# A change to a kernel

A Trainium2 kernel in Tile. Each change is traced through the code before it is run; then its result is given, and at the end why.

## The inputs

The reference program's inputs, by name, type and shape:

~~~text
x: float32 [16, 1024, 32, 32]
L0_conv_w_conv1: float32 [256, 1024]
L0_conv_bn1_s: float32 [256]
L0_conv_bn1_b: float32 [256]
L0_conv_wq: float32 [256, 256]
L0_conv_bnq_s: float32 [256]
L0_conv_bnq_b: float32 [256]
L0_conv_wk: float32 [256, 256]
L0_conv_bnk_s: float32 [256]
L0_conv_bnk_b: float32 [256]
L0_conv_wv: float32 [256, 256]
L0_conv_bnv_s: float32 [256]
L0_conv_bnv_b: float32 [256]
L0_conv_pos_h: float32 [256, 3, 1]
L0_conv_pos_w: float32 [256, 1, 3]
L0_conv_bnatt_s: float32 [256]
L0_conv_bnatt_b: float32 [256]
L0_conv_w_conv3: float32 [1024, 256]
L0_conv_bn3_s: float32 [1024]
L0_conv_bn3_b: float32 [1024]
L1_conv_w1: float32 [256, 1024, 1, 1]
L1_conv_w2: float32 [256, 256, 3, 3]
L1_conv_w3: float32 [1024, 256, 1, 1]
L1_conv_g1: float32 [256]
L1_conv_b1: float32 [256]
L1_conv_m1: float32 [256]
L1_conv_v1: float32 [256]
L1_conv_g2: float32 [256]
L1_conv_b2: float32 [256]
L1_conv_m2: float32 [256]
L1_conv_v2: float32 [256]
L1_conv_g3: float32 [1024]
L1_conv_b3: float32 [1024]
L1_conv_m3: float32 [1024]
L1_conv_v3: float32 [1024]
~~~

## The kernel

This version passes the check below.

~~~python
from contextlib import ExitStack
import concourse.bass as bass
import concourse.tile as tile
from concourse import mybir
from concourse._compat import with_exitstack
from concourse.ap import AP
F32 = mybir.dt.float32
AF = mybir.ActivationFunctionType
ALU = mybir.AluOpType
AX = mybir.AxisListType
P = 128
B, C, H, W = 16, 1024, 32, 32
HW = H * W
WID = 256
NC = C // P
NW = WID // P
HALF = HW // 2
HROWS = H // 2
KK = 9
HEAD_DIM = 8
EPS = 1e-5
RELU = AF.Relu
XSTREAM = 4
NJ = 4
JROWS = H // NJ
JPIX = JROWS * W
PW = W + 2
HALO = (JROWS + 2) * PW
NPOS = 4
G = P // HEAD_DIM
NH = NW * G
NU = 4
NT = H // 2
TILES = NT * NT
_PARAMS = [
    ("L0_conv_bn1_s", NW), ("L0_conv_bn1_b", NW),
    ("L0_conv_bnq_s", NW), ("L0_conv_bnq_b", NW),
    ("L0_conv_bnk_s", NW), ("L0_conv_bnk_b", NW),
    ("L0_conv_bnv_s", NW), ("L0_conv_bnv_b", NW),
    ("L0_conv_bnatt_s", NW), ("L0_conv_bnatt_b", NW),
    ("L0_conv_bn3_s", NC), ("L0_conv_bn3_b", NC),
    ("L1_conv_g1", NW), ("L1_conv_g2", NW), ("L1_conv_g3", NC),
    ("L1_conv_b1", NW), ("L1_conv_b2", NW), ("L1_conv_b3", NC),
    ("L1_conv_m1", NW), ("L1_conv_m2", NW), ("L1_conv_m3", NC),
    ("L1_conv_v1", NW), ("L1_conv_v2", NW), ("L1_conv_v3", NC),
    ("L0_conv_pos_h", 3 * NW), ("L0_conv_pos_w", 3 * NW),
]
_COL = {}
_NPAR = 0
for _n, _k in _PARAMS:
    _COL[_n] = _NPAR
    _NPAR += _k
_NBN = NW + NW + NC
@with_exitstack
def sa_bottleneck_kernel(ctx: ExitStack, tc: tile.TileContext, x, w1t, wqkvt, w3t, u1t, u2t, u3t, params, out):
    nc = tc.nc
    ctx.enter_context(tc.manual_schedule())
    const = ctx.enter_context(tc.tile_pool(name="const", bufs=1))
    wpool = ctx.enter_context(tc.tile_pool(name="wpool", bufs=3))
    xpool = ctx.enter_context(tc.tile_pool(name="xpool", bufs=XSTREAM))
    rpool = ctx.enter_context(tc.tile_pool(name="rpool", bufs=NC))
    hpool = ctx.enter_context(tc.tile_pool(name="hpool", bufs=3))
    apool = ctx.enter_context(tc.tile_pool(name="apool", bufs=1))
    ppool = ctx.enter_context(tc.tile_pool(name="ppool", bufs=4))
    zpool = ctx.enter_context(tc.tile_pool(name="zpool", bufs=1))
    psum = ctx.enter_context(tc.tile_pool(name="psum", bufs=4, space=bass.MemoryType.PSUM))
    dram = ctx.enter_context(tc.tile_pool(name="dram", bufs=1, space=bass.MemoryType.DRAM))
    xs, xr = {}, {}
    def load_x(b, c):
        if b < B:
            t = xpool.tile([P, HW], F32, tag="x", name=f"x_{b}_{c}")
            nc.gpsimd.dma_start(t, x[b, c * P : (c + 1) * P, :])
            xs[b, c] = t
    def load_residual(b, c):
        if b < B:
            t = rpool.tile([P, HW], F32, tag="r", name=f"r_{b}_{c}")
            nc.gpsimd.dma_start(t, x[b, c * P : (c + 1) * P, :])
            xr[b, c] = t
    par = const.tile([P, _NPAR], F32, tag="par", name="par")
    nc.scalar.dma_start(par, params)
    uw = dram.tile([NU, P, NW, NU, WID], F32, tag="uw", name="uw")
    ws = dram.tile([2, P, NW, C], F32, tag="ws", name="ws")
    queue, ready = [], []
    def fetch(name, b):
        t = wpool.tile([P, 2048], F32, tag="w", name=f"{name}_{b}")
        if name[0] == "U":
            i = int(name[1])
            nc.sync.dma_start(t, uw[i].rearrange("p m j o -> p (m j o)"))
            ready.append((name, b, t.rearrange("p (m j o) -> p m j o", m=NW, j=NU)))
            return
        if name in ("w3", "u3"):
            nc.sync.dma_start(t, ws[name == "u3"].rearrange("p n o -> p (n o)"))
            ready.append((name, b, t.rearrange("p (n o) -> p n o", n=NW)))
            return
        src, n = {"w1": (w1t, WID), "wqkv": (wqkvt, 3 * WID), "u1": (u1t, WID)}[name]
        chunks = src.shape[0] // P
        view = t[:, : chunks * n].rearrange("p (c n) -> p c n", n=n)
        nc.sync.dma_start(view, src.rearrange("(c p) n -> p c n", p=P))
        ready.append((name, b, view))
    def more_weights():
        if queue:
            fetch(*queue.pop(0))
    def take(name, b):
        at, of, t = ready.pop(0)
        assert (at, of) == (name, b), (at, of, name, b)
        return t
    def col(name, j, n=1):
        return par[:, _COL[name] + j : _COL[name] + j + n]
    def bn_block(name):
        return par[:, _COL[name] : _COL[name] + _NBN]
    bn_inv = const.tile([P, _NBN], F32, tag="bn_inv", name="bn_inv")
    bn_sh = const.tile([P, _NBN], F32, tag="bn_sh", name="bn_sh")
    bn_a = const.tile([P, _NBN], F32, tag="bn_a", name="bn_a")
    bn_r = const.tile([P, _NBN], F32, tag="bn_r", name="bn_r")
    bn_t = const.tile([P, _NBN], F32, tag="bn_t", name="bn_t")
    nc.vector.tensor_scalar(bn_a, bn_block("L1_conv_v1"), EPS, None, ALU.add)
    nc.scalar.activation(bn_r, bn_a, AF.Sqrt)
    nc.vector.reciprocal(bn_t, bn_r)
    nc.vector.tensor_mul(bn_t, bn_t, bn_a)
    nc.vector.tensor_add(bn_t, bn_t, bn_r)
    nc.vector.tensor_scalar(bn_t, bn_t, 0.5, None, ALU.mult)
    nc.vector.reciprocal(bn_r, bn_t)
    nc.vector.tensor_mul(bn_inv, bn_r, bn_block("L1_conv_g1"))
    nc.vector.tensor_mul(bn_t, bn_inv, bn_block("L1_conv_m1"))
    nc.vector.tensor_sub(bn_sh, bn_block("L1_conv_b1"), bn_t)
    members = const.tile([P, G], F32, tag="members", name="members")
    nc.gpsimd.memset(members, 1.0)
    for base, sign in ((0, 1), (HEAD_DIM - 1, -1)):
        nc.gpsimd.affine_select(
            out=members,
            in_=members,
            compare_op=ALU.is_ge,
            fill=0.0,
            base=base,
            pattern=[[-sign * HEAD_DIM, G]],
            channel_multiplier=sign,
        )
    offsets = const.tile([P, NW, NPOS], F32, tag="offsets", name="offsets")
    pos = const.tile([P, NW, G, NPOS], F32, tag="pos", name="pos")
    for n in range(NW):
        for half, name in enumerate(("L0_conv_pos_h", "L0_conv_pos_w")):
            nc.vector.tensor_tensor(
                offsets[:, n, 2 * half : 2 * half + 2],
                col(name, 3 * n, 2),
                col(name, 3 * n + 2).to_broadcast([P, 2]),
                ALU.subtract,
            )
        nc.vector.tensor_tensor(
            pos[:, n],
            members.unsqueeze(2).to_broadcast([P, G, NPOS]),
            offsets[:, n].unsqueeze(1).to_broadcast([P, G, NPOS]),
            ALU.mult,
        )
    ones = const.tile([P, P], F32, tag="ones", name="ones")
    nc.gpsimd.memset(ones, 1.0)
    eye = const.tile([P, P], F32, tag="eye", name="eye")
    nc.gpsimd.affine_select(
        out=eye, in_=ones, compare_op=ALU.is_equal, fill=0.0, base=0, pattern=[[-1, P]], channel_multiplier=1
    )
    def scaled_weights(which, src, scale):
        t = ppool.tile([P, NW, C], F32, tag="t", name="scaled")
        nc.scalar.dma_start(t, src.rearrange("(n p) o -> p n o", p=P))
        diag = ppool.tile([P, 2 * HW], F32, tag="t", name="diag")[:, :C]
        nc.vector.tensor_tensor(
            diag.rearrange("p (o m) -> p o m", m=P),
            eye.unsqueeze(1).to_broadcast([P, NC, P]),
            scale.unsqueeze(2).to_broadcast([P, NC, P]),
            ALU.mult,
        )
        row = psum.tile([P, C], F32, tag="ps", name="row")
        for half in range(2):
            nc.tensor.matmul(row[:, halves(half)], ones, diag[:, halves(half)], start=True, stop=True)
        for n in range(NW):
            nc.vector.tensor_tensor(t[:, n, :], t[:, n, :], row, ALU.mult)
        nc.scalar.dma_start(ws[which], t)
    def spread(g, dst, shape):
        s = rpool.tile([P, HW], F32, tag="r", name="s")[:, :shape]
        t = rpool.tile([P, HW], F32, tag="r", name="t")[:, :shape]
        nc.vector.tensor_add(s, g(0), g(2))
        nc.vector.tensor_scalar(t, g(1), 0.5, None, ALU.mult)
        nc.vector.scalar_tensor_tensor(dst(1), s, 0.5, t, ALU.mult, ALU.add)
        nc.vector.scalar_tensor_tensor(dst(2), s, 0.5, t, ALU.mult, ALU.subtract)
    def winograd_weights():
        for m in range(NW):
            g = []
            for i in range(3):
                t = rpool.tile([P, HW], F32, tag="r", name="g")[:, : 3 * WID]
                nc.scalar.dma_start(t, u2t[m * P : (m + 1) * P, i * 3 * WID : (i + 1) * 3 * WID])
                g.append(t)
            mid = [rpool.tile([P, HW], F32, tag="r", name="mid")[:, : 3 * WID] for _ in range(2)]
            spread(lambda i: g[i], lambda i: mid[i - 1], 3 * WID)
            for i, row in enumerate((g[0], mid[0], mid[1], g[2])):
                u = ppool.tile([P, 2 * HW], F32, tag="t", name="u")[:, : NU * WID]
                u = u.rearrange("p (j o) -> p j o", j=NU)
                row = row.rearrange("p (j o) -> p j o", j=3)
                spread(lambda j: row[:, j, :], lambda j: u[:, j, :], WID)
                nc.scalar.activation(u[:, 0, :], row[:, 0, :], AF.Identity)
                nc.scalar.activation(u[:, 3, :], row[:, 2, :], AF.Identity)
                nc.scalar.dma_start(uw[i][:, m], u)
            yield
    pads = []
    for name in ("kp", "vh"):
        t = const.tile([P, NW, H + 2, PW], F32, tag=name, name=name)
        nc.gpsimd.memset(t, 0.0)
        pads.append(t)
    kp, vh = pads
    def inside(t, n):
        return t[:, n, 1 : 1 + H, 1 : 1 + W]
    def rows(ap):
        return ap.rearrange("p (r w) -> p r w", w=W)
    def halves(half):
        return slice(half * HALF, (half + 1) * HALF)
    def reduce_conv(chunk, wt, evict):
        ps = [psum.tile([P, HW], F32, tag="ps", name="ps") for _ in range(NW)]
        for c in range(NC):
            src = chunk(c)
            for n in range(NW):
                for half in range(2):
                    nc.tensor.matmul(
                        ps[n][:, halves(half)],
                        wt[:, c, n * P : (n + 1) * P],
                        src[:, halves(half)],
                        start=(c == 0),
                        stop=(c == NC - 1),
                    )
            if c == NC - 1:
                for n in range(NW):
                    evict(n, ps[n])
                more_weights()
            yield c
    class Expand:
        def __init__(self, b, shift):
            self.b, self.shift, self.ahead = b, shift, []
        def seed(self):
            ps = psum.tile([P, HW], F32, tag="ps", name="ps")
            nc.scalar.activation(ps, xr[self.b, len(self.ahead)], AF.Identity)
            self.ahead.append(ps)
        def chunks(self, wt, src, then):
            for o in range(NC):
                ps = self.ahead[o]
                for half in range(2):
                    for n in range(NW):
                        nc.tensor.matmul(
                            ps[:, halves(half)],
                            wt[:, n, o * P : (o + 1) * P],
                            src[:, n, halves(half)],
                            start=False,
                            stop=(n == NW - 1),
                            skip_group_check=True,
                        )
                (self.seed if o + 2 < NC else then)()
                nc.scalar.activation(xr[self.b, o], ps, RELU, bias=self.shift(o), scale=1.0)
                if o == NC - 1:
                    more_weights()
                yield o
    def nothing():
        pass
    def first_conv(b):
        w1 = take("w1", b)
        h = hpool.tile([P, NW, HW], F32, tag="h", name=f"h_{b}")
        def evict(n, ps):
            nc.scalar.activation(
                h[:, n, :], ps, RELU, bias=col("L0_conv_bn1_b", n), scale=col("L0_conv_bn1_s", n)
            )
        hidden[b] = h
        for c in reduce_conv(lambda c: xs.pop((b, c)), w1, evict):
            c += XSTREAM
            load_x(b + c // NC, c % NC)
            yield c - XSTREAM
    hidden, projected, attended = {}, {}, {}
    def by_quarter(name, width, per):
        t = dram.tile([NJ, NW, P * per // HEAD_DIM, width], F32, tag=name, name=name)
        return t.rearrange("j n c w -> n c j w"), t.rearrange("j n (g d) w -> (j n g) (d w)", d=per)
    def project(b):
        wqkv = take("wqkv", b)
        h = hidden.pop(b)
        def conv(which, n):
            ps = psum.tile([P, HW], F32, tag="ps", name="ps")
            at = which * WID + n * P
            for half in range(2):
                for m in range(NW):
                    nc.tensor.matmul(
                        ps[:, halves(half)],
                        wqkv[:, m, at : at + P],
                        h[:, m, halves(half)],
                        start=(m == 0),
                        stop=(m == NW - 1),
                    )
            return ps
        def norm(dst, src, name, n, func):
            nc.scalar.activation(
                dst, src, func,
                bias=col(f"L0_conv_{name}_b", n), scale=col(f"L0_conv_{name}_s", n),
            )
        def halo(name, which, func, pad):
            t = apool.tile([P, HEAD_DIM, HALO], F32, tag=name, name=f"{name}_{b}")
            moved[name] = t.rearrange("p d (r w) -> p d r w", w=PW)
            room, back = by_quarter(name, HALO, HEAD_DIM)
            for n in range(NW):
                norm(inside(pad, n), rows(conv(which, n)), name, n, func)
                block = pad[:, n]
                nc.sync.dma_start(
                    room[n], AP(block.tensor, block.offset, [block.ap[0], [JROWS * PW, NJ], [1, HALO]])
                )
                if n == NW - 1:
                    nc.gpsimd.dma_start(t.rearrange("p d w -> p (d w)"), back)
                yield name, n
        moved = projected[b] = {}
        yield from halo("bnk", 1, RELU, kp)
        q = ppool.tile([P, NW, HW], F32, tag="t", name=f"q_{b}")
        moved["q"] = apool.tile([P, HEAD_DIM, JPIX], F32, tag="qc", name=f"qc_{b}")
        room, back = by_quarter("q", JPIX, HEAD_DIM)
        for n in range(NW):
            norm(q[:, n, :], conv(0, n), "bnq", n, RELU)
            nc.sync.dma_start(room[n], q[:, n, :].rearrange("p (j w) -> p j w", j=NJ))
            if n == NW - 1:
                nc.gpsimd.dma_start(moved["q"].rearrange("p d w -> p (d w)"), back)
            yield "q", n
        for at in halo("bnv", 2, AF.Identity, vh):
            if at[1] == 0:
                ps = psum.tile([P, HW], F32, tag="ps", name="ps")
                for half in range(2):
                    for n in range(NW):
                        nc.tensor.matmul(
                            ps[n * G * NPOS : (n + 1) * G * NPOS, halves(half)],
                            pos[:, n].rearrange("p g t -> p (g t)"),
                            q[:, n, halves(half)],
                            start=True,
                            stop=True,
                        )
                by_offset = ppool.tile([P, 2 * HW], F32, tag="t", name="by_offset")[:, :HW]
                nc.scalar.activation(by_offset, ps, AF.Identity)
                pc = apool.tile([P, NPOS, JPIX], F32, tag="pc", name=f"pc_{b}")
                room, back = by_quarter("pos", JPIX, NPOS)
                by_offset = by_offset.rearrange("p (j w) -> p j w", j=NJ)
                for n in range(NW):
                    nc.sync.dma_start(room[n], by_offset[n * G * NPOS : (n + 1) * G * NPOS])
                nc.gpsimd.dma_start(pc.rearrange("p t w -> p (t w)"), back)
                moved["pos"] = pc
            else:
                more_weights()
            yield at
    def by_row(t):
        return t.rearrange("p d (r w) -> p d r w", w=W)
    def logits(b):
        qc, kc, pc = (projected[b][name] for name in ("q", "bnk", "pos"))
        e = apool.tile([P, KK, JPIX], F32, tag="e", name=f"e_{b}")
        for k in range(KK):
            i, j = divmod(k, 3)
            t = ppool.tile([P, HEAD_DIM, JPIX], F32, tag="t", name="prod")
            nc.vector.tensor_tensor(
                by_row(t), by_row(qc), kc[:, :, i : i + JROWS, j : j + W], ALU.mult
            )
            nc.vector.tensor_add(t[:, 0:4], t[:, 0:4], t[:, 4:8])
            nc.vector.tensor_add(t[:, 0:2], t[:, 0:2], t[:, 2:4])
            nc.vector.tensor_add(e[:, k, :], t[:, 0], t[:, 1])
            yield 4.6
        by_tap = e.rearrange("p (i j) n -> p i j n", i=3)
        shape = [P, 2, 3, JPIX]
        part = by_tap[:, 0:2]
        nc.vector.tensor_tensor(part, part, pc[:, 0:2].unsqueeze(2).to_broadcast(shape), ALU.add)
        shape = [P, 3, 2, JPIX]
        part = by_tap[:, :, 0:2]
        nc.vector.tensor_tensor(part, part, pc[:, 2:4].unsqueeze(1).to_broadcast(shape), ALU.add)
        yield 3.5
        def tree(op, dst):
            t = ppool.tile([P, 2 * HW], F32, tag="t", name="tree")[:, :HW]
            t = t.rearrange("p (k n) -> p k n", k=4)
            nc.vector.tensor_tensor(t, e[:, 0:4, :], e[:, 4:8, :], op)
            nc.vector.tensor_tensor(t[:, 0:2, :], t[:, 0:2, :], t[:, 2:4, :], op)
            nc.vector.tensor_tensor(dst, t[:, 0, :], t[:, 1, :], op)
            nc.vector.tensor_tensor(dst, dst, e[:, 8, :], op)
        mx = apool.tile([P, JPIX], F32, tag="mx", name="mx")
        tree(ALU.max, mx)
        yield 2.7
        nc.vector.tensor_tensor(e, e, mx.unsqueeze(1).to_broadcast([P, KK, JPIX]), ALU.subtract)
        yield 2.6
        yield 2.5
        nc.scalar.activation(e, e, AF.Exp)
        yield 3.0
        se = apool.tile([P, JPIX], F32, tag="se", name="se")
        tree(ALU.add, se)
        nc.vector.reciprocal(se, se)
        yield 3.9
        weights_of[b] = e, se
    weights_of = {}
    def weighted(b):
        e, se = weights_of.pop(b)
        vc = projected.pop(b)["bnv"]
        acc = ppool.tile([P, HEAD_DIM, JPIX], F32, tag="t", name="acc")
        def term(k, dst):
            i, j = divmod(k, 3)
            nc.vector.tensor_tensor(
                by_row(dst),
                rows(e[:, k, :]).unsqueeze(1).to_broadcast([P, HEAD_DIM, JROWS, W]),
                vc[:, :, i : i + JROWS, j : j + W],
                ALU.mult,
            )
        term(0, acc)
        yield 2.3
        for k in range(1, KK):
            t = ppool.tile([P, HEAD_DIM, JPIX], F32, tag="t", name="term")
            term(k, t)
            nc.vector.tensor_add(acc, acc, t)
            yield 4.6
        nc.vector.tensor_mul(acc, acc, se.unsqueeze(1).to_broadcast([P, HEAD_DIM, JPIX]))
        a = hpool.tile([P, NW, HW], F32, tag="h", name=f"a_{b}")
        room, back = by_quarter("a", JPIX, HEAD_DIM)
        nc.sync.dma_start(back, acc.rearrange("p d w -> p (d w)"))
        for n in range(NW):
            nc.gpsimd.dma_start(a[:, n, :].rearrange("p (j w) -> p j w", j=NJ), room[n])
        attended[b] = a
        yield 2.3
    def finish_attended(b):
        for n in range(NW):
            nc.scalar.activation(
                attended[b][:, n, :], attended[b][:, n, :], RELU,
                bias=col("L0_conv_bnatt_b", n), scale=col("L0_conv_bnatt_s", n),
            )
    def attend(b):
        yield from logits(b)
        yield from weighted(b)
    def last_conv(b):
        return Expand(b, lambda o: col("L0_conv_bn3_b", o))
    def reduce_one(b):
        def evict(n, ps):
            nc.scalar.activation(
                inside(vh, n), rows(ps), RELU, bias=bn_sh[:, n : n + 1], scale=bn_inv[:, n : n + 1]
            )
        yield from reduce_conv(lambda c: xr[b, c], take("u1", b), evict)
    def transform(b):
        SIGNS = ((0, 2, ALU.subtract), (1, 2, ALU.add), (2, 1, ALU.subtract), (1, 3, ALU.subtract))
        for i0, i1, op in SIGNS:
            t = zpool.tile([P, NW, NT, PW], F32, tag="tv", name="tv")
            nc.vector.tensor_tensor(
                t, vh[:, :, i0 : i0 + 2 * NT - 1 : 2, :], vh[:, :, i1 : i1 + 2 * NT - 1 : 2, :], op
            )
            v = ppool.tile([P, NU, NW, TILES], F32, tag="t", name="v")
            for j, (j0, j1, opj) in enumerate(SIGNS):
                nc.vector.tensor_tensor(
                    v[:, j].rearrange("p n (r w) -> p n r w", w=NT),
                    t[:, :, :, j0 : j0 + 2 * NT - 1 : 2],
                    t[:, :, :, j1 : j1 + 2 * NT - 1 : 2],
                    opj,
                )
            yield v
    def winograd_conv(b, forms, early):
        h2 = hpool.tile([P, NW, HW], F32, tag="h", name=f"h2_{b}")
        hidden_one[b] = h2
        image = h2.rearrange("p n (r two w) -> p two (n r) w", two=2, w=W)
        even, odd = ([image[:, parity, :, at::2] for at in range(2)] for parity in range(2))
        us, sums, firsts, diffs = {}, {}, {}, {}
        def small(name, bufs=2):
            return zpool.tile([P, NW * TILES], F32, tag=name, name=name, bufs=bufs)
        def by_tile(ap):
            return ap.rearrange("p (r w) -> p r w", w=NT)
        def products(i, j, at, start):
            if i not in us:
                us[i] = take(f"U{i}", b), early.pop(0)
                sums[i] = psum.tile([P, 2, NW * TILES], F32, tag="ps", name="ps")
            u, v = us[i]
            for n in range(NW):
                for m in range(NW):
                    nc.tensor.matmul(
                        sums[i][:, at, n * TILES : (n + 1) * TILES],
                        u[:, m, j, n * P : (n + 1) * P],
                        v[:, j, m, :],
                        start=(start and m == 0 and n == 0),
                        stop=(m == NW - 1),
                        skip_group_check=True,
                    )
        def first(i):
            products(i, 1, 0, True)
            firsts[i] = small("m1")
            nc.scalar.activation(firsts[i], sums[i][:, 0], AF.Identity)
        def third(i):
            products(i, 3, 1, True)
        def second(i):
            products(i, 2, 0, False)
            both = small("m12")
            nc.scalar.activation(both, sums[i][:, 0], AF.Identity)
            diffs[i] = small("d", 1)
            nc.vector.scalar_tensor_tensor(diffs[i], firsts[i], 2.0, both, ALU.mult, ALU.subtract)
        def last(i):
            products(i, 0, 0, False)
            more_weights()
            one, three = (by_tile(sums[i][:, at]) for at in range(2))
            two = by_tile(diffs[i])
            if i < 2:
                to = (even, odd)[i]
                nc.vector.tensor_tensor(to[1], two, three, ALU.subtract)
                nc.scalar.activation(to[0], one, AF.Identity)
                if i == 1:
                    for at in range(2):
                        nc.vector.tensor_tensor(even[at], even[at], odd[at], ALU.add)
            else:
                nc.vector.tensor_tensor(two, two, three, ALU.subtract)
                for at, z in enumerate((one, two)):
                    if i == 2:
                        nc.vector.tensor_tensor(even[at], even[at], z, ALU.add)
                    nc.vector.tensor_tensor(odd[at], odd[at], z, ALU.subtract)
            if i == 0:
                early.append(next(forms))
        early.append(next(forms))
        for part, i in (
            (first, 0), (third, 0), (first, 1), (second, 0), (third, 1), (last, 0), (second, 1),
            (first, 2), (third, 2), (last, 1), (second, 2), (first, 3), (last, 2), (second, 3),
            (third, 3), (last, 3),
        ):
            part(i)
            yield part, i
    hidden_one = {}
    def finish_winograd(b):
        h2 = hidden_one[b]
        for n in range(NW):
            nc.scalar.activation(
                h2[:, n, :], h2[:, n, :], RELU,
                bias=bn_sh[:, NW + n : NW + n + 1], scale=bn_inv[:, NW + n : NW + n + 1],
            )
    def expand_last(b):
        return Expand(b, lambda o: bn_sh[:, 2 * NW + o : 2 * NW + o + 1])
    class Side:
        def __init__(self):
            self.parts, self.owed = None, 0.0
        def start(self, parts):
            self.finish()
            self.parts, self.owed = parts, 0.0
        def leave(self, us):
            if self.parts is None:
                return
            self.owed += us
            while self.owed > 0:
                cost = next(self.parts, None)
                if cost is None:
                    self.parts = None
                    return
                self.owed -= cost
        def finish(self):
            self.leave(1e9)
    side = Side()
    def along(main, us):
        for _ in main:
            side.leave(us)
    BEHIND = 3
    def cycle(b, conv3):
        for o in conv3.chunks(take("w3", b), attended.pop(b), nothing):
            if o < BEHIND and b > 0:
                load_residual(b, NC - BEHIND + o)
            side.leave(3.0)
        along(reduce_one(b), 3.0)
        forms = transform(b)
        early = []
        if 0 < b and b + 2 < B:
            for c in first_conv(b + 2):
                if c in (0, 3):
                    early.append(next(forms))
                else:
                    side.leave(3.0)
        else:
            early += [next(forms), next(forms)]
        last = expand_last(b)
        more = b + 2 < B
        for at, _ in enumerate(winograd_conv(b, forms, early)):
            if not more and at in (12, 14):
                last.seed()
        if more:
            for at in project(b + 2):
                if at == ("bnk", 0):
                    finish_winograd(b)
                elif at == ("q", 1):
                    side.finish()
                    last.seed()
                elif at == ("bnv", 0):
                    last.seed()
                side.leave(3.0)
            side.start(attend(b + 2))
        else:
            side.finish()
            finish_winograd(b)
        following = last_conv(b + 1) if b + 1 < B else None
        for o in last.chunks(
            take("u3", b), hidden_one.pop(b), following.seed if following else nothing
        ):
            nc.scalar.dma_start(out[b, o * P : (o + 1) * P, :], xr.pop((b, o)))
            if o >= BEHIND:
                load_residual(b + 1, o - BEHIND)
            if o == 4 and following:
                finish_attended(b + 1)
            side.leave(3.0)
        return following
    queue += [("w1", 0), ("wqkv", 0), ("w1", 1), ("w1", 2), ("wqkv", 1)]
    for b in range(B):
        queue += [("w3", b), ("u1", b)]
        if 0 < b and b + 2 < B:
            queue.append(("w1", b + 2))
        queue += [(f"U{i}", b) for i in range(NU)]
        if b + 2 < B:
            queue.append(("wqkv", b + 2))
        queue.append(("u3", b))
    load_x(0, 0)
    more_weights()
    for c in range(1, XSTREAM):
        load_x(0, c)
    more_weights()
    more_weights()
    forms = winograd_weights()
    for c in first_conv(0):
        if c in (2, 4):
            next(forms)
    scaled_weights(0, w3t, col("L0_conv_bn3_s", 0, NC))
    scaled_weights(1, u3t, bn_inv[:, 2 * NW : 2 * NW + NC])
    along(project(0), 0.0)
    for c in range(NC):
        load_residual(0, c)
    side.start(attend(0))
    along(first_conv(1), 3.4)
    along(first_conv(2), 3.4)
    conv3 = last_conv(0)
    for at in project(1):
        if at == ("q", 1):
            side.finish()
            conv3.seed()
        elif at == ("bnv", 0):
            conv3.seed()
        side.leave(3.4)
    finish_attended(0)
    side.start(attend(1))
    for b in range(B):
        conv3 = cycle(b, conv3)
def kernel(**inputs):
    import numpy as _np
    import concourse.bacc as _bacc
    import concourse.tile as _tile
    from concourse import mybir as _mybir
    from concourse.bass_utils import run_bass_kernel_spmd as _run
    a = {name: _np.asarray(v) for name, v in inputs.items()}
    def columns(v):
        v = v.reshape(-1, P, v.size // v.shape[0])
        return v.transpose(1, 0, 2).reshape(P, -1)
    layout = {
        "x": a["x"].reshape(B, C, HW),
        "w1t": a["L0_conv_w_conv1"].T,
        "wqkvt": _np.concatenate([a[f"L0_conv_w{n}"].T for n in "qkv"], axis=1),
        "w3t": a["L0_conv_w_conv3"].T,
        "u1t": a["L1_conv_w1"].reshape(WID, C).T,
        "u2t": a["L1_conv_w2"].transpose(1, 2, 3, 0).reshape(WID, KK * WID),
        "u3t": a["L1_conv_w3"].reshape(C, WID).T,
        "params": _np.concatenate([columns(a[name]) for name, _ in _PARAMS], axis=1),
    }
    nc = _bacc.Bacc("TRN2", target_bir_lowering=False, num_devices=1)
    arrays, args = {}, []
    for name, v in layout.items():
        v = _np.ascontiguousarray(v)
        arrays[f"in_{name}_dram"] = v
        args.append(
            nc.dram_tensor(f"in_{name}_dram", v.shape, _mybir.dt.from_np(v.dtype), kind="ExternalInput").ap()
        )
    args.append(nc.dram_tensor("out_0_dram", (B, C, HW), _mybir.dt.float32, kind="ExternalOutput").ap())
    with _tile.TileContext(nc) as tc:
        sa_bottleneck_kernel(tc, *args)
    r = _run(nc, [arrays], core_ids=[0])
    return r.results[0]["out_0_dram"].reshape(B, C, H, W)
~~~

## The check

Each version is built for the chip and then run in the instruction-level simulator with its race detector on. The run must end, and the outputs must be finite and agree with the reference within bounds. A version can fail by a data race, a semaphore race, a deadlock, NaN or inf, wrong values, a read of memory that it has not written, or a refusal by the build. The simulator fills memory that was never written with NaN and refuses most reads of bytes that still belong to an earlier tile. Tile gives a tile its slot at its first write; tiles of one tag take their slots in the order in which the code first writes them, while other ready work may be reordered; a deadlock over slots is found when the kernel is built.

## Change 1, to the kernel above

~~~diff
--- before.py
+++ after.py
@@ -21,6 +21,7 @@
 EPS = 1e-5
 RELU = AF.Relu
 XSTREAM = 4
+AHEAD = 4
 NJ = 4
 JROWS = H // NJ
 JPIX = JROWS * W
@@ -69,7 +70,7 @@
     def load_x(b, c):
         if b < B:
             t = xpool.tile([P, HW], F32, tag="x", name=f"x_{b}_{c}")
-            nc.gpsimd.dma_start(t, x[b, c * P : (c + 1) * P, :])
+            (nc.scalar if b < AHEAD else nc.gpsimd).dma_start(t, x[b, c * P : (c + 1) * P, :])
             xs[b, c] = t
     def load_residual(b, c):
         if b < B:
@@ -95,7 +96,12 @@
         src, n = {"w1": (w1t, WID), "wqkv": (wqkvt, 3 * WID), "u1": (u1t, WID)}[name]
         chunks = src.shape[0] // P
         view = t[:, : chunks * n].rearrange("p (c n) -> p c n", n=n)
-        nc.sync.dma_start(view, src.rearrange("(c p) n -> p c n", p=P))
+        src = src.rearrange("(c p) n -> p c n", p=P)
+        if b == 0 and name == "w1":
+            for c in range(chunks):
+                nc.sync.dma_start(view[:, c], src[:, c])
+        else:
+            nc.sync.dma_start(view, src)
         ready.append((name, b, view))
     def more_weights():
         if queue:
@@ -157,9 +163,7 @@
     nc.gpsimd.affine_select(
         out=eye, in_=ones, compare_op=ALU.is_equal, fill=0.0, base=0, pattern=[[-1, P]], channel_multiplier=1
     )
-    def scaled_weights(which, src, scale):
-        t = ppool.tile([P, NW, C], F32, tag="t", name="scaled")
-        nc.scalar.dma_start(t, src.rearrange("(n p) o -> p n o", p=P))
+    def scale_row(scale):
         diag = ppool.tile([P, 2 * HW], F32, tag="t", name="diag")[:, :C]
         nc.vector.tensor_tensor(
             diag.rearrange("p (o m) -> p o m", m=P),
@@ -170,9 +174,13 @@
         row = psum.tile([P, C], F32, tag="ps", name="row")
         for half in range(2):
             nc.tensor.matmul(row[:, halves(half)], ones, diag[:, halves(half)], start=True, stop=True)
+        return row
+    def scaled_weights(which, src, row):
+        t = ppool.tile([P, NW, C], F32, tag="t", name="scaled")
+        nc.sync.dma_start(t, src.rearrange("(n p) o -> p n o", p=P))
         for n in range(NW):
             nc.vector.tensor_tensor(t[:, n, :], t[:, n, :], row, ALU.mult)
-        nc.scalar.dma_start(ws[which], t)
+        nc.sync.dma_start(ws[which], t)
     def spread(g, dst, shape):
         s = rpool.tile([P, HW], F32, tag="r", name="s")[:, :shape]
         t = rpool.tile([P, HW], F32, tag="r", name="t")[:, :shape]
@@ -185,7 +193,7 @@
             g = []
             for i in range(3):
                 t = rpool.tile([P, HW], F32, tag="r", name="g")[:, : 3 * WID]
-                nc.scalar.dma_start(t, u2t[m * P : (m + 1) * P, i * 3 * WID : (i + 1) * 3 * WID])
+                nc.sync.dma_start(t, u2t[m * P : (m + 1) * P, i * 3 * WID : (i + 1) * 3 * WID])
                 g.append(t)
             mid = [rpool.tile([P, HW], F32, tag="r", name="mid")[:, : 3 * WID] for _ in range(2)]
             spread(lambda i: g[i], lambda i: mid[i - 1], 3 * WID)
@@ -194,9 +202,9 @@
                 u = u.rearrange("p (j o) -> p j o", j=NU)
                 row = row.rearrange("p (j o) -> p j o", j=3)
                 spread(lambda j: row[:, j, :], lambda j: u[:, j, :], WID)
-                nc.scalar.activation(u[:, 0, :], row[:, 0, :], AF.Identity)
-                nc.scalar.activation(u[:, 3, :], row[:, 2, :], AF.Identity)
-                nc.scalar.dma_start(uw[i][:, m], u)
+                nc.vector.tensor_copy(u[:, 0, :], row[:, 0, :])
+                nc.vector.tensor_copy(u[:, 3, :], row[:, 2, :])
+                nc.sync.dma_start(uw[i][:, m], u)
             yield
     pads = []
     for name in ("kp", "vh"):
@@ -450,8 +458,8 @@
         image = h2.rearrange("p n (r two w) -> p two (n r) w", two=2, w=W)
         even, odd = ([image[:, parity, :, at::2] for at in range(2)] for parity in range(2))
         us, sums, firsts, diffs = {}, {}, {}, {}
-        def small(name, bufs=2):
-            return zpool.tile([P, NW * TILES], F32, tag=name, name=name, bufs=bufs)
+        def small(name):
+            return zpool.tile([P, NW * TILES], F32, tag=name, name=name, bufs=2)
         def by_tile(ap):
             return ap.rearrange("p (r w) -> p r w", w=NT)
         def products(i, j, at, start):
@@ -479,7 +487,7 @@
             products(i, 2, 0, False)
             both = small("m12")
             nc.scalar.activation(both, sums[i][:, 0], AF.Identity)
-            diffs[i] = small("d", 1)
+            diffs[i] = small("d")
             nc.vector.scalar_tensor_tensor(diffs[i], firsts[i], 2.0, both, ALU.mult, ALU.subtract)
         def last(i):
             products(i, 0, 0, False)
@@ -503,9 +511,9 @@
                 early.append(next(forms))
         early.append(next(forms))
         for part, i in (
-            (first, 0), (third, 0), (first, 1), (second, 0), (third, 1), (last, 0), (second, 1),
-            (first, 2), (third, 2), (last, 1), (second, 2), (first, 3), (last, 2), (second, 3),
-            (third, 3), (last, 3),
+            (third, 0), (first, 0), (third, 1), (second, 0), (first, 1), (last, 0), (second, 1),
+            (third, 2), (first, 2), (last, 1), (third, 3), (first, 3), (second, 2), (second, 3),
+            (last, 2), (last, 3),
         ):
             part(i)
             yield part, i
@@ -541,7 +549,7 @@
     def along(main, us):
         for _ in main:
             side.leave(us)
-    BEHIND = 3
+    BEHIND = 1
     def cycle(b, conv3):
         for o in conv3.chunks(take("w3", b), attended.pop(b), nothing):
             if o < BEHIND and b > 0:
@@ -550,7 +558,7 @@
         along(reduce_one(b), 3.0)
         forms = transform(b)
         early = []
-        if 0 < b and b + 2 < B:
+        if has_first(b):
             for c in first_conv(b + 2):
                 if c in (0, 3):
                     early.append(next(forms))
@@ -559,23 +567,25 @@
         else:
             early += [next(forms), next(forms)]
         last = expand_last(b)
-        more = b + 2 < B
+        more, late = b + 2 < B, b + 2 < AHEAD
         for at, _ in enumerate(winograd_conv(b, forms, early)):
-            if not more and at in (12, 14):
+            if (late or not more) and at in (12, 14):
                 last.seed()
-        if more:
+        def projections():
             for at in project(b + 2):
-                if at == ("bnk", 0):
+                if at == ("bnk", 0) and not late:
                     finish_winograd(b)
                 elif at == ("q", 1):
                     side.finish()
-                    last.seed()
-                elif at == ("bnv", 0):
+                    if not late:
+                        last.seed()
+                elif at == ("bnv", 0) and not late:
                     last.seed()
                 side.leave(3.0)
             side.start(attend(b + 2))
+        if more and not late:
+            projections()
         else:
-            side.finish()
             finish_winograd(b)
         following = last_conv(b + 1) if b + 1 < B else None
         for o in last.chunks(
@@ -584,45 +594,50 @@
             nc.scalar.dma_start(out[b, o * P : (o + 1) * P, :], xr.pop((b, o)))
             if o >= BEHIND:
                 load_residual(b + 1, o - BEHIND)
-            if o == 4 and following:
+            if o == 4 and following and not late:
+                side.finish() if not more else None
                 finish_attended(b + 1)
             side.leave(3.0)
+        if late:
+            projections()
+            finish_attended(b + 1)
         return following
-    queue += [("w1", 0), ("wqkv", 0), ("w1", 1), ("w1", 2), ("wqkv", 1)]
+    def has_first(b):
+        return AHEAD <= b + 2 < B
+    queue += [("w1", 0), ("wqkv", 0), ("w1", 1), ("w1", 2), ("wqkv", 1), ("w1", 3)]
     for b in range(B):
         queue += [("w3", b), ("u1", b)]
-        if 0 < b and b + 2 < B:
+        if has_first(b):
             queue.append(("w1", b + 2))
         queue += [(f"U{i}", b) for i in range(NU)]
+        after = [("u3", b)]
         if b + 2 < B:
-            queue.append(("wqkv", b + 2))
-        queue.append(("u3", b))
+            after.insert(1 if b + 2 < AHEAD else 0, ("wqkv", b + 2))
+        queue += after
     load_x(0, 0)
     more_weights()
     for c in range(1, XSTREAM):
         load_x(0, c)
     more_weights()
     more_weights()
-    forms = winograd_weights()
-    for c in first_conv(0):
-        if c in (2, 4):
-            next(forms)
-    scaled_weights(0, w3t, col("L0_conv_bn3_s", 0, NC))
-    scaled_weights(1, u3t, bn_inv[:, 2 * NW : 2 * NW + NC])
+    scales = [scale_row(col("L0_conv_bn3_s", 0, NC)), scale_row(bn_inv[:, 2 * NW : 2 * NW + NC])]
+    scaled_weights(0, w3t, scales[0])
+    scaled_weights(1, u3t, scales[1])
+    for _ in winograd_weights():
+        pass
+    along(first_conv(0), 0.0)
     along(project(0), 0.0)
     for c in range(NC):
         load_residual(0, c)
     side.start(attend(0))
     along(first_conv(1), 3.4)
     along(first_conv(2), 3.4)
+    along(project(1), 3.4)
+    along(first_conv(3), 3.4)
+    side.finish()
     conv3 = last_conv(0)
-    for at in project(1):
-        if at == ("q", 1):
-            side.finish()
-            conv3.seed()
-        elif at == ("bnv", 0):
-            conv3.seed()
-        side.leave(3.4)
+    for _ in range(2):
+        conv3.seed()
     finish_attended(0)
     side.start(attend(1))
     for b in range(B):
~~~

### Trace

1. Hunks in order.
- `AHEAD = 4`. `load_x` issues from `nc.scalar` for b < 4 (tag "x").
- `fetch` splits w1 of b = 0 into eight sync DMAs into one "w" tile.
- `scale_row` is separated from `scaled_weights`; the scaled and Winograd weight DMAs move to sync; two Identity activations become `nc.vector.tensor_copy`.
- `small` loses its `bufs` argument: zpool tag "d" goes from 1 buffer to 2.
- The Winograd parts are reordered: `third` before `first`, and `(third, 3)` and `(first, 3)` before `(second, 2)`.
- `BEHIND` goes 3 to 1 (tag "r").
- `cycle` gains `has_first`, `late` and `projections`; a `side.finish()` moves.
- The weight queue and the prologue are reordered; `first_conv(3)` moves ahead of the loop.

2. x loads. For first_conv(3), c = 4..7 call `load_x(4, 0..3)`, on gpsimd because 4 < AHEAD is false. ACT and Pool may both issue plain DMAs. Each load follows in the code the matmuls that read the slot's old chunk, so the four "x" slots turn over.

3. Split w1. `view[:, c]` is [128, 256], as is `src[:, c]`. The eight pieces fill everything `wt[:, c, ...]` reads.

4. Scale rows. Two `row` tiles take two of four PSUM slots, two banks each. Each half is a 512-column fp32 matmul with `start=True`, one bank. `ones` and `eye` are written before the first call, and `halves` is defined by then. Only VectorE reads `row`, as one tensor input from PSUM. The "t" slots hold two `diag` and up to two `scaled`, which is four.

5. Winograd weights. Tag "r" holds 3 `g`, 2 `mid`, `s` and `t`: 7 of 8. The copies write u[:, 0] and u[:, 3], `spread` writes 1 and 2, so `u` is full before its DMA. `uw` and `ws` are stored in the code before any fetch of U or w3.

6. Part order and PSUM. `sums[i]` is [128, 2, 512] fp32: at = 0 is one bank, at = 1 the next. Does `third` with start=True, issued first, disturb `first`? The Trainium skill's PSUM page says `first_mm` clears bits only in the output's own 2 KiB bank, so bank 1 leaves bank 0 alone. `second` and `last` add to bank 0 after `first` has set its bits there. sums[0] is finished at index 5 and sums[1] at 9, sums[3] starts at 10, and late seeds come at 12 and 14: at most four slots.

7. Forms and weights. `early` holds v0, v1, v2 at the start, and `last(0)` appends v3 before index 10. U0..U2 are ready, U3 is fetched in `last(0)`; the takes come in order 0, 1, 2, 3. Diffs: `second(2)` at 12 and `second(3)` at 13 both precede `last(2)` at 14, so two "d" tiles live at once. That is the use of the second buffer.

8. SBUF total. The passing code wrote `small("d", 1)` while its siblings had 2, so is there room? Bytes per partition, tiles padded to 32:
- const: par 96 × 4 = 384; five bn tiles of 48 padded to 64 = 320; members 64; offsets 32; pos 512; ones 512; eye 512; kp and vh 2 × (2·34·34·4 = 9248) = 18496. Sum 20832.
- wpool 3 × 8192 = 24576. Running 45408.
- xpool 4 × 4096 = 16384. Running 61792.
- rpool 8 × 4096 = 32768. Running 94560.
- hpool 3 × 8192 = 24576. Running 119136.
- apool: bnk and bnv 8·340·4 = 10880 each; qc 8192; pc 4096; e 9216; mx 1024; se 1024. Sum 45312. Running 164448.
- ppool 4 × 8192 = 32768. Running 197216.
- zpool before: tv 2·16·34·4 = 4352; m1 4096; m12 4096; d 2048. Sum 14592. Total 211808.
- zpool after: d is 4096, sum 16640. Total 213856.

9. The limit. The Trainium skill's SBUF page gives 224 KiB active less 16 KiB of DMA-descriptor scratch, about 208 KiB = 212992 bytes. Before, 211808 leaves 1184 free. After, 213856 is 864 bytes over. No hunk shrinks a tile or a pool to pay for the 2048 added bytes, and the pools all stay open for the whole kernel through `ctx.enter_context`, so none can overlap another. The page's "≈" leaves a little doubt about the exact figure.

10. Prologue side work. `along(project(1), 3.4)` no longer finishes attend(0) before bnv. Leaves before ("bnv", 1): 21 × 3.4 = 71.4, with the side parts run to 75.7 (term k = 3). So the DMA into the single "bnv" slot stands in the code before terms 4..8 read the old tile. Does that close a cycle? The DMA waits on gpsimd; terms 4..8 run on VectorE and need only e, the old bnv and "t" slots; first_conv(3) takes its x from ACT. None of them waits on gpsimd, so no cycle appears in the printed lines.

11. h slots. After first_conv(3): h_2, h_3, and a_0 make three. Cycle 0: h2_0 takes a_0's slot, and a_1 appears in `projections` at ("q", 1), after `last.chunks` has read h2_0. Three again. Cycle 2: h_4, h2_2, a_3, also three.

12. Residuals with BEHIND = 1. Index o − 1 of b + 1 loads at o ≥ 1, index 7 at o = 0 of the next cycle; its seed is at o = 5. The following seeds at o = 6 and 7 read indices 0 and 1, loaded at 1 and 2.

13. Queue order. Late cycles queue u3 before wqkv, and `take("u3")` precedes `projections()`, so the assertion in `take` holds. For b = 14, `side.finish()` at o == 4 creates attended[15] before `finish_attended(15)`.

14. Weighing. Data order, flags, slots and queue names hold on the printed lines; step 10 is the only schedule doubt, and it shows no cycle. The second "d" buffer takes SBUF from 211808 to 213856 against 212992. That is met on every schedule, at allocation, before anything runs. The forecast is a refusal by the build for lack of space.

Verdict before the run: the build refuses it (chance of passing: 17 in 100).

### Result

The version was refused by the build.

~~~text
ValueError: Not enough space for pool "zpool" with 16.25 kb per partition, max_allocated=0 in MemoryType.SB. There was 15.25 kb per partition left
  Pool allocated at kernel.py:66
  line 675, in kernel: sa_bottleneck_kernel(tc, *args)
~~~

## Trying a fix

Steps 8 and 9 found it: `small("d")` with two buffers lifts "zpool" from 14.25 to the 16.25 kb refused against 15.25 left. Returning to one buffer requires `(last, 2)` before `(second, 3)`, otherwise step 7's two live "d" tiles deadlock.

~~~diff
--- before.py
+++ after.py
@@ -459,6 +459,6 @@
         even, odd = ([image[:, parity, :, at::2] for at in range(2)] for parity in range(2))
         us, sums, firsts, diffs = {}, {}, {}, {}
-        def small(name):
-            return zpool.tile([P, NW * TILES], F32, tag=name, name=name, bufs=2)
+        def small(name, bufs=2):
+            return zpool.tile([P, NW * TILES], F32, tag=name, name=name, bufs=bufs)
         def by_tile(ap):
             return ap.rearrange("p (r w) -> p r w", w=NT)
@@ -488,5 +488,5 @@
             both = small("m12")
             nc.scalar.activation(both, sums[i][:, 0], AF.Identity)
-            diffs[i] = small("d")
+            diffs[i] = small("d", 1)
             nc.vector.scalar_tensor_tensor(diffs[i], firsts[i], 2.0, both, ALU.mult, ALU.subtract)
         def last(i):
@@ -513,6 +513,6 @@
         for part, i in (
             (third, 0), (first, 0), (third, 1), (second, 0), (first, 1), (last, 0), (second, 1),
-            (third, 2), (first, 2), (last, 1), (third, 3), (first, 3), (second, 2), (second, 3),
-            (last, 2), (last, 3),
+            (third, 2), (first, 2), (last, 1), (third, 3), (first, 3), (second, 2), (last, 2),
+            (second, 3), (last, 3),
         ):
             part(i)
~~~

"zpool" returns to 14.25 kb, 1 kb under the space left. Every `last(i)` now reads its "d" tile before `second(i + 1)` writes the next, so one buffer suffices; `sums[2]`, `sums[3]` and two seeds still fit four PSUM slots. The remaining risk is what the refusal hid: in the prologue the DMA into the single "bnv" slot precedes terms 4 to 8 in the code. No cycle is visible there, so passing is likelier than not. Chance of passing: 66 in 100.

The patched version passed the check.

The run confirms that space was the fault and that one "d" buffer with `(last, 2)` moved ahead of `(second, 3)` builds and gives right values; the patched version was not run on a chip. It cures the fault for the check and gives up the second buffer and one place of the new order. The buffer edit and the order edit did not run apart, so the deadlock named for one "d" buffer with change 1's part order rests on reasoning.

## Why change 1 failed

The rule that decides is the message's: a pool must fit in what the other open pools leave. The code supplies the sizes. Before the change, `small("d", 1)` kept `zpool` 1024 bytes under that space, and the old part order ran each `last(i)` before `second(i + 1)`, so that one buffer was enough.

On a chip. The build refuses this version, so no program exists and nothing reaches a chip.

The trace in hindsight. The forecast was right. Step 8 decided it, with 16640 bytes for the new zpool.

Step 9 is false in its margins: "leaves 1184 free" and "864 bytes over". The 15.25 kb left are 15616 bytes, so 1024 were free before and 1024 are missing in the changed version. The step's limit of 212992 bytes would leave 212992 − 197216 = 15776; the printed lines do not show where the other 160 bytes go, and the limit was taken from an approximate figure. Step 14 repeats that limit.

Step 10's doubt, the "bnv" DMA placed before terms 4..8 in the code, is settled for the check: the patched version keeps that order and runs without deadlock. Its count of 21 × 3.4 = 71.4 against 75.7 holds.

To carry over. When a change raises a tag's buffer count or its largest tile in a nearly full SBUF, add up every pool in bytes and compare the growth with the spare space. Treat a limit taken from an approximate figure as uncertain; here the sum against it was off by 160 bytes.
